# A change to a kernel

A Trainium2 kernel in raw Bass. Each change is traced through the code before it is run; then its result is given, and at the end why.

## The inputs

The reference program's inputs, by name, type and shape:

~~~text
L0_attn_x: float32 [4, 512, 128]
L0_attn_ln_g: float32 [128]
L0_attn_ln_b: float32 [128]
L0_attn_mh_g: float32 [8, 64]
L0_attn_mh_b: float32 [8, 64]
L0_attn_W_up_l: float32 [256, 128]
L0_attn_b_up_l: float32 [256]
L0_attn_W_up_r: float32 [512, 128]
L0_attn_b_up_r: float32 [512]
L0_attn_W_down: float32 [128, 512]
L0_attn_b_down: float32 [128]
L0_attn_conv_w: float32 [4]
L0_attn_conv_b: float32 []
L0_attn_W_skip: float32 [512, 256]
L0_attn_b_skip: float32 [512]
L0_attn_W_i: float32 [8, 256]
L0_attn_b_i: float32 [8]
L0_attn_W_f: float32 [8, 256]
L0_attn_b_f: float32 [8]
L0_attn_W_o: float32 [512, 256]
L0_attn_b_o: float32 [512]
L0_attn_W_q: float32 [512, 256]
L0_attn_b_q: float32 [512]
L0_attn_W_k: float32 [512, 256]
L0_attn_b_k: float32 [512]
L0_attn_W_v: float32 [512, 256]
L0_attn_b_v: float32 [512]
L0_ffn_w_router: float32 [128, 8]
L0_ffn_w1: float32 [8, 128, 512]
L0_ffn_b1: float32 [8, 512]
L0_ffn_w2: float32 [8, 512, 128]
L0_ffn_b2: float32 [8, 128]
~~~

## The kernel

This version passes the check below. Parts that the changes do not touch are left out, as marked.

~~~python
import math
from contextlib import ExitStack
import concourse.bass as bass
from concourse import mybir
F32 = mybir.dt.float32
F32R = mybir.dt.float32r
BF16 = mybir.dt.bfloat16
I32 = mybir.dt.int32
U32 = mybir.dt.uint32
ALU = mybir.AluOpType
ACT = mybir.ActivationFunctionType
AX_X = mybir.AxisListType.X
P = 128
D = 128
NT = 16
# ... lines 16 to 20 left out
FC = F // P
NBLK = NT + NE - 1
W1C = F + FC
SLOT = D + 1
RING = 4
H = 8
HD = 64
HID = H * HD
# ... lines 29 to 58 left out
        self.before = self.base + self.n
# ... lines 60 to 63 left out
def macaron(nc, x, consts, colpack, rowpack, w_router, w1, w2, b2, wul, wult, wurt, wqt, wkt, wskt, wvt, wot,
            wift, wdt, out):
    x_v = x.rearrange("(t p) d -> p t d", p=P)
    out_v = out.rearrange("(t p) d -> p t d", p=P)
    slots = [nc.dram_tensor(f"slots_{f}", [NBLK * P, SLOT], F32, kind="Internal").ap() for f in range(2)]
    by_token = [nc.dram_tensor(f"by_token_{f}", [NT * P + NBLK * P, D], F32, kind="Internal").ap() for f in range(2)]
    with ExitStack() as ctx:
# ... lines 71 to 75 left out
        with ExitStack() as first:
# ... lines 77 to 80 left out
            WQT, WKT, WSKT = (whole(name, [P, 2, HID]) for name in ("WQT", "WKT", "WSKT"))
# ... lines 82 to 86 left out
        with ExitStack() as second:
            second.enter_context(nc.sbuf_tensor("BEFORE_XN1", [P, NE * FC * D + 4 * HID], F32))
            XN1 = second.enter_context(nc.sbuf_tensor("XN1", [P, NT, SLOT], F32))
# ... lines 90 to 96 left out
        X = sb("X", [P, NT, D])
# ... lines 98 to 110 left out
        WDT = sb("WDT", [P, FC, D])
# ... lines 112 to 129 left out
        XN0 = sb("XN0", [P, NT, SLOT])
        XN = [XN0, XN1]
        XNT = sb("XNT", [P, 4, 512])
        ST = sb("ST", [P, NT, 6])
        LNA = sb("LNA", [P, 8, NT])
        EX = sb("EX", [P, NT, NE])
        OH = sb("OH", [P, NT, NE])
        RT = sb("RT", [P, 8, NT])
        TOTE = sb("TOTE", [P, NE, NT])
        INCL = sb("INCL", [P, NE, NT])
        RK = sb("RK", [P, NT, NE])
        CMP = sb("CMP", [P, NE, NT])
# ... lines 142 to 145 left out
        POS = sb("POS", [P, NT], U32)
        MHALF = sb("MHALF", [P, NT])
        XB = sb("XB", [P, RING, SLOT])
        IDX = sb("IDX", [P, RING], U32)
# ... lines 150 to 152 left out
        YB = sb("YB", [P, RING, D])
        QKT = sb("QKT", [P, 8, 512])
        QT, KT = QKT[:, 0:4, :], QKT[:, 4:8, :]
        FILL = QKT[:, :, :].rearrange("p a n -> p (a n)")[:, 0:NBLK * SLOT].rearrange("p (k w) -> p k w", w=SLOT)
# ... lines 157 to 206 left out
        x_loaded = [sem(f"x_loaded_{q}") for q in range(4)]
        first_loaded, consts_loaded, cols_loaded = sem("first_loaded"), sem("consts_loaded"), sem("cols_loaded")
        ffn_loaded, folds_loaded, attn_loaded = sem("ffn_loaded"), sem("folds_loaded"), sem("attn_loaded")
        router_sum, router_ready = sem("router_sum"), sem("router_ready")
        cleared, constants_cast = sem("cleared"), sem("constants_cast")
        counted, picks_ready = sem("counted"), sem("picks_ready")
        bif_scaled, bif_full, carry_ready = sem("bif_scaled"), sem("bif_full"), sem("carry_ready")
        fill_made, out_stored = sem("fill_made"), sem("out_stored")
        slots_filled = [sem(f"slots_filled_{f}") for f in range(2)]
        dve_step, pool_step = sem("dve_step"), sem("pool_step")
        def per_ffn(name):
            return [sem(f"{name}_{f}") for f in range(2)]
        def per_ffn_ring(name, n=RING):
            return [[sem(f"{name}_{f}_{i}") for i in range(n)] for f in range(2)]
        var_ready, rstd_ready, xn_ready = per_ffn("var_ready"), per_ffn("rstd_ready"), per_ffn("xn_ready")
        shift_ready = per_ffn("shift_ready")
        xt_full, xt_copied, logits_full = per_ffn("xt_full"), per_ffn("xt_copied"), per_ffn("logits_full")
        shifted, exp_ready, onehot_ready = per_ffn("shifted"), per_ffn("exp_ready"), per_ffn("onehot_ready")
        ranks_full, pos_ready, scattered = per_ffn("ranks_full"), per_ffn("pos_ready"), per_ffn("scattered")
        eid_ready, xb_loaded = per_ffn("eid_ready"), per_ffn_ring("xb_loaded")
        xbt_full, xbt_copied, w1_copied = per_ffn("xbt_full"), per_ffn("xbt_copied"), per_ffn("w1_copied")
        idx_copied = per_ffn("idx_copied")
        h_full, relu_act, relu_dve = per_ffn("h_full"), per_ffn("relu_act"), per_ffn("relu_dve")
        y_full, y_ready, y_sent = per_ffn("y_full"), per_ffn("y_ready"), per_ffn_ring("y_sent")
        y_loaded, ffn_done = per_ffn_ring("y_loaded"), per_ffn("ffn_done")
        folds_ready, fold_full, folds_split = sem("folds_ready"), sem("fold_full"), sem("folds_split")
        skip_bias_ready = sem("skip_bias_ready")
        attn_consts = sem("attn_consts")
        w2_loaded, w_high, w_low = sem("w2_loaded"), sem("w_high"), sem("w_low")
        xt_high, xc_high, xc_low = sem("xt_high"), sem("xc_high"), sem("xc_low")
        a_var, a_rstd, z_ready, u_ready = sem("a_var"), sem("a_rstd"), sem("z_ready"), sem("u_ready")
        ubd_ready = sem("ubd_ready")
        pj_full, pj_free = sem("pj_full"), [sem(f"pj_free_{i}") for i in range(2)]
        tr_full, tr_free = sem("tr_full"), sem("tr_free")
        tanh_ready, xc_ready, rows_ready = sem("tanh_ready"), sem("xc_ready"), sem("rows_ready")
        rth_ready, m3_ready = sem("rth_ready"), sem("m3_ready")
        dm_full, dm_free, st_full, pt_ready = sem("dm_full"), sem("dm_free"), sem("st_full"), sem("pt_ready")
        hv_full, hv_read, cs_ready, qs_ready = sem("hv_full"), sem("hv_read"), sem("cs_ready"), sem("qs_ready")
        cen_ready, sq_ready, hvar_ready = sem("cen_ready"), sem("sq_ready"), sem("hvar_ready")
        hn_ready, outg_ready = sem("hn_ready"), sem("outg_ready")
        PJ = bank[0:2]
        TR, DM = bank[2], bank[3]
        SB = bank[4:6]
        NB_ = bank[6:8]
        PJ_USES = ["z", "x0", "x1", "v0", "o0", "gates", "r0", "q0", "q1", "q2", "q3", "k0", "k1", "k2", "k3", "s0",
                   *(f"{what}{c}" for c in range(1, NC) for what in "vors")]
        NPJ = len(PJ_USES)
        TR_USES = ["k0", "k1", "u0", "k2", "u1", "o0", "d0", "k3", "u2", "o1", "d1", "o2", "d2", "o3", "d3"]
        NTR = len(TR_USES)
        def pj_bank(use):
            return PJ_USES.index(use) % 2
        def pj_full_at(b, use):
            return pj_full, b * NPJ + PJ_USES.index(use) + 1
        def pj_read_at(b, use):
            return pj_free[pj_bank(use)], b * (NPJ // 2) + PJ_USES.index(use) // 2 + 2
        DM_USES = ["carry", "columns", *(f"{what}{c}" for c in range(NC) for what in ("even", "odd", "state"))]
        NDM = len(DM_USES)
        def dm_full_at(b, use):
            return dm_full, b * NDM + DM_USES.index(use) + 1
        def dm_read_at(b, use):
            return dm_free, b * NDM + DM_USES.index(use) + 2
        def tr_at(b, use):
            return b * NTR + TR_USES.index(use) + 1
        def tr_read_at(b, use):
            return tr_free, tr_at(b, use) + 1
        def tr_full_at(b, use):
            return tr_full, tr_at(b, use)
        block = ctx.enter_context(nc.Block())
        def over_blocks(eng, turn):
            for j in range(RING):
                turn(j, j, 0)
            with eng.Fori(1, NBLK // RING) as n:
                for j in range(RING):
                    turn(RING * n + j, j, n)
            for j in range(NBLK % RING):
                turn(NBLK // RING * RING + j, j, NBLK // RING)
        GROUPS = [[(0, NT // 2), (NT // 2, NT)], [(0, NT - 4), (NT - 4, NT)]]
        TAIL = NBLK // RING * RING
        @block.sync
        def _(sp):
            for q in range(4):
                sp.dma_start(X[:, 4 * q:4 * q + 4, :], x_v[:, 4 * q:4 * q + 4, :]).then_inc(x_loaded[q], 16)
            sp.wait_ge(fill_made, 1)
            sp.dma_start(slots[0].rearrange("(k p) w -> p k w", p=P), FILL).then_inc(slots_filled[0], 16)
            sp.dma_start(COLS[:, :], colpack).then_inc(cols_loaded, 16)
            sp.dma_start(BROWS[0:1, :], rowpack[0:NBROW].unsqueeze(0)).then_inc(cols_loaded, 16)
            sp.dma_start(ROWS[:, :], rowpack[NBROW:NBROW + NROW].partition_broadcast(P)).then_inc(cols_loaded, 16)
            sp.dma_start(K[:, FIRST:], consts[:, FIRST:KEPT]).then_inc(consts_loaded, 16)
            sp.dma_start(W1[:, :, :], w1).then_inc(ffn_loaded, 16)
            sp.dma_start(W2[:, :, :, :], w2).then_inc(ffn_loaded, 16)
            sp.dma_start(B2[:, :, :], b2.partition_broadcast(P)).then_inc(ffn_loaded, 16)
            sp.dma_start(slots[1].rearrange("(k p) w -> p k w", p=P), FILL).then_inc(slots_filled[1], 16)
            for f in range(2):
                if f == 1:
                    sp.wait_ge(pj_full, NB * NPJ)
                    sp.dma_start(W2[:, :, :, :], w2).then_inc(w2_loaded, 16)
                def load_block(k, j):
                    sp.dma_start(XB[:, j, :], slots[f][bass.ds(k * P, P), :]).then_inc(xb_loaded[f][j], 16)
                def turn(k, j, n):
                    if isinstance(k, int) and k + RING >= NBLK:
                        return
                    sp.wait_ge(xbt_full[f], k + 1)
                    sp.wait_ge(idx_copied[f], k + 1)
                    load_block(k + RING, j)
                sp.wait_ge(scattered[f], 16 * NT)
                for j in range(RING):
                    load_block(j, j)
                with sp.Fori(0, TAIL // RING - 1) as n:
                    for j in range(RING):
                        turn(RING * n + j, j, n)
                for k in range(TAIL - RING, NBLK):
                    turn(k, k % RING, k // RING)
                for j in range(RING):
                    sp.wait_ge(y_sent[f][j], 16 * len(range(j, NBLK, RING)))
                if f == 0:
                    sp.wait_ge(slots_filled[1], 16)
                for q in range(4):
                    sp.dma_start(YG[:, 4 * q:4 * q + 4, :], by_token[f][512 * q:512 * (q + 1), :]
                                 .rearrange("(t p) d -> p t d", p=P)).then_inc(y_loaded[f][q], 16)
            for g in range(4):
                sp.wait_ge(ffn_done[1], 4 * g + 4)
                sp.dma_start(out_v[:, 4 * g:4 * g + 4, :], X[:, 4 * g:4 * g + 4, :]).then_inc(out_stored, 16)
            sp.wait_ge(out_stored, 64)
        @block.gpsimd
        def _(pool):
            g = nc.gpsimd
            step = Steps(pool, pool_step)
            step.did(g.memset(MHALF[:, :], -0.5))
            def count(at, pattern, base, per_partition):
                n = math.prod(num for _, num in pattern)
                return g.iota(IO[:, at:at + n], pattern, base=base, channel_multiplier=per_partition,
                              allow_small_or_imprecise_dtypes=True)
            step.did(count(0, [[0, 1]], 0, 1))
            step.did(count(1, [[-Q, 3]], -Q, 1))
            step.did(count(4, [[8, 3]], 8, 0))
            step.did(count(8, [[2, 4]], 0, 0))
            step.did(count(16, [[0, 4], [1, Q]], 0, 0))
            step.settle()
            count(144, [[1, NC], [0, H]], 0, 0).then_inc(counted, 1)
            step.did(g.memset(FILL, 0.0))
            step.settle()
            def rstd(f, group):
                lo, hi = GROUPS[f][group]
                pool.wait_ge(var_ready[f], group + 1)
                g.tensor_tensor(LNA[:, 5, lo:hi], LNA[:, 4, lo:hi], MHALF[:, lo:hi], ALU.pow).then_inc(rstd_ready[f], 1)
            def token_numbers(f):
                step.do(g.tensor_copy(XN[f][:, :, D], const("token")))
            def ffn(f):
                if f == 0:
                    pool.wait_ge(first_loaded, 32)
                    g.tensor_copy(FILL[:, :, D], const("fill")).then_inc(fill_made, 1)
                    rstd(0, 0)
                rstd(f, 1)
                if f == 0:
                    g.memset(ZB[:, :, :], 1.0)
                    g.memset(VX[:, :, :, :], 1.0).then_inc(cleared, 1)
                token_numbers(f)
                pool.wait_ge(slots_filled[f], 16)
                pool.wait_ge(pos_ready[f], 1)
                pool.wait_ge(xn_ready[f], NT)
                for t in range(NT):
                    g.indirect_dma_start(out=slots[f], out_offset=bass.IndirectOffsetOnAxis(ap=POS[:, t:t + 1], axis=0),
                                         in_=XN[f][:, t, :], in_offset=None).then_inc(scattered[f], 16)
                for k in range(NBLK):
                    j = k % RING
                    pool.wait_ge(y_ready[f], k + 1)
                    g.indirect_dma_start(out=by_token[f],
                                         out_offset=bass.IndirectOffsetOnAxis(ap=IDX[:, j:j + 1], axis=0),
                                         in_=YB[:, j, :], in_offset=None).then_inc(y_sent[f][j], 16)
            def norms(b):
                pool.wait_ge(a_var, b + 1)
                g.tensor_tensor(LA[:, 6:8, :], LA[:, 4:6, :], MHALF[:, 0:8].rearrange("p (i j) -> p i j", i=2),
                                ALU.pow).then_inc(a_rstd, 1)
            def add_bdown(b):
                pool.wait_ge(u_ready, b + 1)
                g.tensor_tensor(UB[:, :, :], UB[:, :, :],
                                row("bdown", D).unsqueeze(1).to_broadcast([P, 4, D]), ALU.add).then_inc(ubd_ready, 1)
            def head_norm(b, c):
                n = b * NC + c
                pool.wait_ge(hvar_ready, n + 1)
                step.do(g.tensor_tensor(HS[:, 3, :], HS[:, 2, :], MHALF[:, 0:H], ALU.pow))
                step.do(g.tensor_tensor(H2[:, :, :], H2[:, :, :],
                                        HS[:, 3, :].unsqueeze(2).to_broadcast([P, H, HD]), ALU.mult))
                step.do(g.tensor_tensor(H2[:, :, :], H2[:, :, :],
                                        row("mhg", HID).rearrange("p (h d) -> p h d", h=H), ALU.mult))
                pool.wait_ge(*pj_read_at(b, f"s{c}"))
                g.tensor_tensor(H2[:, :, :].rearrange("p h d -> p (h d)"), H2[:, :, :].rearrange("p h d -> p (h d)"),
                                SK[c], ALU.add).then_inc(hn_ready, 1)
            def sequence(b, last):
                if not last:
                    norms(b + 1)
                else:
                    rstd(1, 0)
                head_norm(b, 0)
                head_norm(b, 1)
                if not last:
                    add_bdown(b + 1)
                head_norm(b, 2)
                head_norm(b, 3)
            ffn(0)
            pool.wait_ge(cols_loaded, 48)
            norms(0)
            add_bdown(0)
            with pool.Fori(0, NB - 1) as b:
                step.loop(b, 3 * NC)
                sequence(b, False)
            step.looped(NB - 1)
            sequence(NB - 1, True)
            ffn(1)
        @block.scalar
        def _(act):
            a = nc.scalar
            act.dma_start(K[:, 0:FIRST], consts[:, 0:FIRST]).then_inc(first_loaded, 16)
            act.dma_start(WR[:, :], w_router).then_inc(first_loaded, 16)
            for dst, src in ((WULT[:, :], wult), (WURT[:, :], wurt), (WVT[:, :, :], wvt), (WOT[:, :, :], wot),
                             (WIFT[:, :, :], wift)):
                act.dma_start(dst, src).then_inc(folds_loaded, 16)
            for dst, src in ((WQT[:, :, :], wqt), (WKT[:, :, :], wkt), (WSKT[:, :, :], wskt), (WDT[:, :, :], wdt)):
                act.dma_start(dst, src).then_inc(attn_loaded, 16)
            def xn_channels(f, q):
                act.wait_ge(xt_full[f], q + 1)
                a.activation(XNT[:, q, :], bank[q % 2][:, :], ACT.Copy).then_inc(xt_copied[f], 1)
            def layer_norm(f, group):
                act.wait_ge(shift_ready[f], group + 1)
                for t in range(*GROUPS[f][group]):
                    a.activation(XN[f][:, t, 0:D], X[:, t, :], ACT.Identity, scale=LNA[:, 5, t:t + 1],
                                 bias=LNA[:, 6, t:t + 1]).then_inc(xn_ready[f], 1)
            def ffn(f):
                for q in range(3 * f, 4):
                    xn_channels(f, q)
                if f == 0:
                    layer_norm(0, 0)
                layer_norm(f, 1)
                act.wait_ge(shifted[f], 1)
                a.activation(EX[:, :, :], EX[:, :, :], ACT.Exp).then_inc(exp_ready[f], 1)
                if f == 0:
                    act.wait_ge(consts_loaded, 16)
                    a.activation(IDB[:, :], ident, ACT.Copy)
                    a.activation(MASKB[:, :], const("mask"), ACT.Copy)
                    act.wait_ge(picks_ready, 1)
                    a.activation(SELQ[:, :, :].rearrange("p c (h s) -> p (c h) s", h=H),
                                 PICK[:, :, :].rearrange("p c h -> p (c h)").unsqueeze(2).to_broadcast([P, NC * H, P]),
                                 ACT.Copy).then_inc(constants_cast, 1)
                    act.wait_ge(fold_full, 2)
                    a.activation(WCH[:, :], bank[5][:, 0:256], ACT.Copy).then_inc(w_high, 1)
                    act.wait_ge(fold_full, 4)
                    act.wait_ge(skip_bias_ready, 1)
                    for high, i in ((WURH, 6), (WVH, 7), (WOH, 4)):
                        a.activation(high[:, :], bank[i][:, :], ACT.Copy).then_inc(w_high, 1)
                def x_block(k, j):
                    act.wait_ge(xbt_full[f], k + 1)
                    a.activation(XBT[:, j % 2, :], bank[j % 2][:, 0:P], ACT.Copy).then_inc(xbt_copied[f], 1)
                def relu(k, j):
                    act.wait_ge(h_full[f], 2 * k + 1)
                    for c in range(2):
                        ins = a.activation(HT[:, j % 2, c, :], bank[2 + j % 2][:, c * P:(c + 1) * P], ACT.Relu,
                                           bias=W1R[:, j % 2, F + c:F + c + 1])
                    ins.then_inc(relu_act[f], 1)
                def turn(k, j, n):
                    if not (isinstance(k, int) and k + 2 >= NBLK):
                        x_block(k + 2, (j + 2) % RING)
                    if not (isinstance(k, int) and k + 1 >= NBLK):
                        relu(k + 1, (j + 1) % RING)
                x_block(0, 0)
                x_block(1, 1)
                relu(0, 0)
                over_blocks(act, turn)
            def head_in(b):
                act.wait_ge(*pj_full_at(b, "z"))
                a.activation(XTH[:, :], PJ[0][:, :], ACT.Copy).then_inc(xt_high, 1)
            def head_silu(b):
                act.wait_ge(xc_ready, b + 1)
                for j in range(2):
                    act.wait_ge(*pj_full_at(b, f"x{j}"))
                    i = pj_bank(f"x{j}")
                    a.activation(YH[:, j, :], PJ[i][:, :], ACT.Identity, scale=0.5, bias=HBX[:, j:j + 1])\
                     .then_inc(pj_free[i], 1)
                act.wait_ge(*pj_read_at(b, "x0"))
                act.wait_ge(*pj_read_at(b, "x1"))
                a.activation(TH, YH, ACT.Tanh).then_inc(tanh_ready, 1)
            def round_xc(b):
                act.wait_ge(xc_ready, b + 2)
                a.activation(XCH[:, :, :], XC[:, :, :], ACT.Copy).then_inc(xc_high, 1)
            def head_gates(b):
                act.wait_ge(*pj_full_at(b, "gates"))
                i = pj_bank("gates")
                a.activation(TIF[:, 1, :], PJ[i][:, P:2 * P], ACT.Tanh, scale=1.0 / CAP, bias=BIF[:, 1:2])
                a.activation(TIF[:, 0, :], PJ[i][:, 0:P], ACT.Tanh, scale=1.0 / CAP, bias=BIF[:, 0:1])\
                 .then_inc(pj_free[i], 1)
            def head_qk(b, m):
                use = f"q{m}" if m < 4 else f"k{m - 4}"
                act.wait_ge(*pj_full_at(b, use))
                i = pj_bank(use)
                a.activation(QKT[:, m, :], PJ[i][:, :], ACT.Identity, bias=col("bq", m)).then_inc(pj_free[i], 1)
            def head_columns(b):
                act.wait_ge(*dm_full_at(b, "columns"))
                cols = DM[:, 0:2 * P].rearrange("p (i c r) -> p i c r", i=2, c=NC)
                per_chunk = DM[:, 2 * P:2 * P + 2 * NC * NP_].rearrange("p (i c m) -> p i c m", i=2, c=NC)
                a.activation(AC[:, :, :], cols[:, 0, :, 0:H], ACT.Copy)
                a.activation(EW[:, :, :], cols[:, 1, :, 0:H], ACT.Exp)
                a.activation(MINB[:, :, :], per_chunk[:, 1], ACT.Copy)
                a.activation(DEC[:, :, :], per_chunk[:, 0], ACT.Exp).then_inc(dm_free, 1)
                act.wait_ge(*dm_read_at(b, "columns"))
            def take(b, c, what):
                act.wait_ge(*pj_full_at(b, f"{what}{c}"))
                i = pj_bank(f"{what}{c}")
                if what == "v":
                    a.activation(VX[:, c % 2, :, 0:HD], PJ[i][:, :].rearrange("p (h d) -> p h d", h=H), ACT.Copy)\
                        .then_inc(pj_free[i], 1)
                elif what == "o":
                    a.activation(OT[:, c % 2, :], PJ[i][:, :], ACT.Tanh, scale=0.5).then_inc(pj_free[i], 1)
                elif what == "r":
                    a.activation(RTH[:, :], PJ[i][:, :], ACT.Tanh, scale=0.5).then_inc(rth_ready, 1)
                else:
                    a.activation(SK[c], PJ[i][:, :], ACT.Copy).then_inc(pj_free[i], 1)
            def decays(b, c, hf):
                n = b * NC + c
                act.wait_ge(pt_ready, 2 * n + 1)
                act.wait_ge(*dm_full_at(b, f"{('even', 'odd')[hf]}{c}"))
# ... lines 526 to 591 left out
            def split_weights():
                act.wait_ge(y_full[0], NBLK)
                act.wait_ge(attn_consts, 1)
                act.wait_ge(attn_loaded, 64)
                for high, weights, scale in ((WQH, WQT, 1.0), (WKH, WKT, HD ** -0.5), (WSKH, WSKT, 1.0)):
# ... lines 597 to 616 left out
        def _(pe):
# ... lines 618 to 645 left out
            def ffn(f):
# ... lines 647 to 703 left out
                def turn(k, j, n):
                    e = pe.value_load(EID[0:1, bass.ds(k, 1)], min_val=0, max_val=NE - 1)
# ... lines 706 to 724 left out
            def head_z(b):
                pe.wait_ge(z_ready, b + 1)
                dst = pj_wait(b, "z")
                for j in range(4):
                    ins = t_.transpose(dst[:, j * P:(j + 1) * P], ZB[:, j, :], ident)
# ... lines 730 to 736 left out
            def head_gates(b):
                pe.wait_ge(xc_ready, b + 2)
                dst = pj_wait(b, "gates")
                for w in (1, 0):
                    for j in range(2):
                        for c in range(NC):
                            ins = mm(dst[c * Q:(c + 1) * Q, w * P:(w + 1) * P], WIF4[:, j, w, :],
# ... lines 744 to 749 left out
            def head_qk(b, high, low, name, between=None):
                if name == "q":
                    pe.wait_ge(xc_low, b + 1)
                for m in range(4):
                    if m == 1 and between:
                        between()
                    dst = pj_wait(b, f"{name}{m}")
                    for j in range(2):
                        at = slice(m * P, (m + 1) * P)
                        ins = mm3(dst[:, :], (high[:, j, at], low[:, j, at]), (XCH[:, j, :], XCL[:, j, :]),
                                  j == 0, j == 1)
                    ins.then_inc(pj_full, 1)
            def head_columns(b):
                pe.wait_ge(rows_ready, b + 1)
                dst = dm_wait(b, "columns")
                for i in range(2):
                    t_.transpose(dst[:, i * P:(i + 1) * P], AG[:, i, :], ident)
                mm(dst[:, 2 * P:2 * P + 2 * NC * NP_], DECLQ[:, :], GM[:, :, :].rearrange("p i n -> p (i n)"))\
                    .then_inc(dm_full, 1)
            def k_tokens(b, c):
                dst = tr_wait(b, f"k{c}")
                for m in range(4):
                    ins = t_.transpose(dst[:, m * P:(m + 1) * P], KT[:, m, c * P:(c + 1) * P], ident)
                ins.then_inc(tr_full, 1)
            def project(b, c, what):
# ... lines 775 to 780 left out
                dst = pj_wait(b, f"{what}{c}")
                if what == "s":
                    mm(dst[:, :], ONESR[:, :], SKIPB[:, :], True, False)
                for n, (x_, w_) in enumerate(parts):
                    ins = mm3(dst[:, :], x_, w_, what != "s" and n == 0, n == len(parts) - 1)
# ... lines 786 to 821 left out
            def to_state(b, c):
                pe.wait_ge(*pj_read_at(b, f"v{c}"))
                pe.wait_ge(*tr_read_at(b, f"k{c}"))
                dst = tr_wait(b, f"u{c}")
                for h in range(H):
                    rows = slice((h % 2) * HD, (h % 2 + 1) * HD)
                    ins = mm(dst[rows, (h // 2) * 65:(h // 2 + 1) * 65], KW[:, c % 2, h, :], VX[:, c % 2, h, :])
# ... lines 829 to 837 left out
            def transpose_out(b, c):
                pe.wait_ge(outg_ready, b * NC + c + 2)
                dst = tr_wait(b, f"o{c}")
                for m in range(4):
                    ins = t_.transpose(dst[:, m * P:(m + 1) * P], OUT[:, m * P:(m + 1) * P], ident)
                ins.then_inc(tr_full, 1)
            def down_out(b, c):
                dst = tr_wait(b, f"d{c}")
                for m in range(4):
                    ins = mm(dst[:, 0:D], OUTT[:, m, :], WDT[:, m, :], m == 0, m == 3)
# ... lines 848 to 928 left out
        def _(dve):
# ... lines 930 to 967 left out
            def ffn(f):
# ... lines 969 to 976 left out
                logits = bank[3][:, 0:NT * NE].rearrange("p (t e) -> p t e", e=NE)
                do(v.tensor_reduce(RT[:, 0, :], logits, AX_X, ALU.max))
                do(v.tensor_tensor(OH[:, :, :], logits, bc(RT[:, 0, :], [P, NT, NE]), ALU.is_equal))
                rev = const("rev").unsqueeze(1).to_broadcast([P, NT, NE])
                do(v.tensor_tensor(OH[:, :, :], OH[:, :, :], rev, ALU.mult))
                do(v.tensor_reduce(RT[:, 1, :], OH[:, :, :], AX_X, ALU.max))
                v.tensor_tensor(OH[:, :, :], rev, bc(RT[:, 1, :], [P, NT, NE]), ALU.is_equal)\
# ... lines 984 to 989 left out
                do(v.tensor_tensor(CMP[:, :, :], bc(INCL[:, :, NT - 1], [P, NE, NT]),
                                   const("thr").unsqueeze(1).to_broadcast([P, NE, NT]), ALU.is_gt))
# ... lines 992 to 995 left out
                do(v.scalar_tensor_tensor(out=INCL[:, :, :], in0=bc(EB[:, 2, :], [P, NE, NT]), scalar=float(P),
# ... lines 997 to 1002 left out
                do(v.tensor_tensor(EX[:, :, :], logits, bc(RT[:, 0, :], [P, NT, NE]), ALU.subtract))
                v.tensor_tensor(EX[:, :, :], EX[:, :, :], bc(LNA[:, 5, :], [P, NT, NE]), ALU.mult)\
# ... lines 1005 to 1020 left out
                def copy_idx(k, j):
                    dve.wait_ge(xbt_full[f], k + 1)
                    if not (isinstance(k, int) and k < RING):
                        dve.wait_ge(y_sent[f][j], 4 * (k - j))
                    v.tensor_copy(IDX[:, j:j + 1], XB[:, j, D:D + 1]).then_inc(idx_copied[f], 1)
                def copy_w1(k, j):
                    e = dve.value_load(EID[0:1, bass.ds(k, 1)], min_val=0, max_val=NE - 1)
# ... lines 1028 to 1038 left out
                def add_b2(k, j):
                    dve.wait_ge(y_full[f], k + 1)
                    v.tensor_tensor(YB[:, j, :], bank[6 + j % 2][:, 0:D], B2R[:, j, :], ALU.add).then_inc(y_ready[f], 1)
# ... lines 1042 to 1156 left out
            def norm_moments(b):
                for j in range(4):
                    did(v.bn_stats(SA[:, j, :], X[:, bass.ds(b * 4 + j, 1), :].rearrange("p a d -> p (a d)")))
# ... lines 1160 to 1163 left out
                xs = X[:, bass.ds(b * 4, 4), :]
# ... lines 1165 to 1170 left out
            def add_u(b):
                xs = X[:, bass.ds(b * 4, 4), :]
                dve.wait_ge(ubd_ready, b + 1)
                do(v.tensor_tensor(xs, xs, UB[:, :, :], ALU.add))
            def low_weights():
                dve.wait_ge(w_high, 5)
                did(v.tensor_tensor(WQL[:, :, :], WQT[:, :, :], WQH[:, :, :].bitcast(F32), ALU.subtract))
                dve.wait_ge(w_high, 6)
                did(v.scalar_tensor_tensor(out=WKL[:, :, :], in0=WKT[:, :, :], scalar=HD ** -0.5,
                                           in1=WKH[:, :, :].bitcast(F32), op0=ALU.mult, op1=ALU.subtract))
                dve.wait_ge(w_high, 7)
                did(v.tensor_tensor(WSKL[:, :, :], WSKT[:, :, :], WSKH[:, :, :].bitcast(F32), ALU.subtract))
# ... lines 1183 to 1289 left out
            def update_x(b, c):
                dve.wait_ge(*tr_full_at(b, f"d{c}"))
                t = X[:, bass.ds(b * 4 + c, 1), :].rearrange("p a d -> p (a d)")
# ... lines 1293 to 1360 left out
def _shape_constants(np):
# ... lines 1362 to 1370 left out
    for part in range(3):
        k[32 * part:32 * part + H, CONST["sel"][0]:CONST["sel"][0] + H * P] = -np.repeat(np.eye(H), P, axis=1)
# ... lines 1373 to 1375 left out
    put("thr", np.tile(P * np.arange(NT), (P, 1)))
    put("fill", NT * P + P * np.arange(NBLK)[None, :] + p)
    put("token", P * np.arange(NT)[None, :] + p)
    put("blk", np.tile(np.arange(24), (P, 1)))
    put("reset", np.tile(np.arange(S) % P != 0, (P, 1)))
    put("reset16", np.tile(np.arange(NE * NT) % NT != 0, (P, 1)))
    return k
def kernel(**inputs):
# ... lines 1384 to 1404 left out
    w1 = np.concatenate([a["f_w1"].transpose(1, 0, 2), a["f_b1"].reshape(NE, FC, P).transpose(2, 0, 1)], axis=2)
    arrays = {
        "x": a["x"].reshape(NT * P, D), "consts": _shape_constants(np), "colpack": cols, "rowpack": rows,
        "w_router": a["f_w_router"], "w1": w1, "w2": a["f_w2"].reshape(NE, FC, P, D).transpose(2, 0, 1, 3),
        "b2": a["f_b2"], "wul": a["W_up_l"].reshape(2, P, D).transpose(1, 0, 2),
        "wult": np.concatenate([np.zeros((P, 3), np.float32), a["W_up_l"].T], axis=1), "wurt": a["W_up_r"].T,
        "wqt": kmajor(a["W_q"]), "wkt": kmajor(a["W_k"]), "wskt": kmajor(a["W_skip"]), "wvt": kmajor(a["W_v"]),
        "wot": kmajor(a["W_o"]), "wift": gates, "wdt": kmajor(a["W_down"]),
# ... lines 1413 to 1418 left out
    args.append(nc.dram_tensor("out", (NT * P, D), F32, kind="ExternalOutput").ap())
# ... lines 1420 to 1422 left out
~~~

## The check

Each version is built for the chip and then run in the instruction-level simulator with its race detector on. The run must end, and the outputs must be finite and agree with the reference within bounds. A version can fail by a data race, a semaphore race, a deadlock, NaN or inf, wrong values, a read of memory that it has not written, or a refusal by the build. The simulator fills memory that was never written with NaN and refuses most reads of bytes that still belong to an earlier tile.

## Change 1, to the kernel above

~~~diff
--- before.py
+++ after.py
@@ -370,9 +370,15 @@
                 for k in range(NBLK):
                     j = k % RING
                     pool.wait_ge(y_ready[f], k + 1)
-                    g.indirect_dma_start(out=by_token[f],
+                    if f == 0:
+                        g.indirect_dma_start(out=by_token[f],
                                          out_offset=bass.IndirectOffsetOnAxis(ap=IDX[:, j:j + 1], axis=0),
                                          in_=YB[:, j, :], in_offset=None).then_inc(y_sent[f][j], 16)
+                    else:
+                        g.indirect_dma_start(out=out,
+                                         out_offset=bass.IndirectOffsetOnAxis(ap=IDX[:, j:j + 1], axis=0),
+                                         in_=YB[:, j, :], in_offset=None, bounds_check=NT * P - 1, oob_is_err=False,
+                                         compute_op=ALU.add).then_inc(y_sent[f][j], 16)
             def norms(b):
                 pool.wait_ge(a_var, b + 1)
                 g.tensor_tensor(LA[:, 6:8, :], LA[:, 4:6, :], MHALF[:, 0:8].rearrange("p (i j) -> p i j", i=2),
~~~

### Trace

1. The diff has one hunk, in `ffn(f)` on gpsimd.
   - For `f == 0` the scatter to `by_token[f]` is unchanged.
   - For `f == 1` the destination becomes `out`, with `bounds_check=NT * P - 1`, `oob_is_err=False` and `compute_op=ALU.add`. It still reads `YB[:, j, :]` and `IDX[:, j:j + 1]`, and still increments `y_sent[1][j]` by 16.
   - No other line changes: the loads from `by_token[f]` and the final stores to `out_v` stay.

2. Are the operands legal? The DMA is issued from gpsimd, and the Trainium skill's DMA page ties accumulation during DMA to exactly that engine (SWDGE). Source and destination are both fp32: `YB` is `[P, RING, D]`, and `out` is declared `(NT * P, D)`, so row width 128 matches. `IDX` is U32 with one index per partition. No printed line makes this a build refusal.

3. Do indices stay legal? `POS` scatters token rows into slots, and `XN[f][:, :, D]` holds `token` = P*t + p, so real rows carry 0..2047. Empty slots carry `fill` = 2048 + 128*k + p. The bound is 16*128 - 1 = 2047. A real row passes and every filler row, from 2048 up, is dropped without an error.
   - In the old form fillers landed in the tail of `by_token`, which has `NT * P + NBLK * P` rows. `out` has no such tail, and the bound covers that.

4. Could two accumulates lose an addition? The skill warns that duplicate indices, or an unordered accumulate to the same bytes, lose updates. Each token number is placed once per FFN by the `NT` scatters of `XN[f][:, t, :]`. Blocks k=0, k=1, a middle k=9 and the last k=NBLK-1 therefore name disjoint real rows. Nothing printed makes a row repeat, so two blocks in flight do not meet in one row.

5. Do the semaphores still count? Ring slot j gets 16 per turn: after k=0, `y_sent[1][0]` is 16; after k=4 it is 32. SP waits for `16 * len(range(j, NBLK, RING))`, the same total. `copy_idx` waits `4 * (k - j)`: for k=4, j=0 that is 16, and for k=9, j=1 it is 32, two completions of slot 1. `IDX` reuse is thus guarded by full completion. No wait is left without its increments.

6. What does the accumulate read in `out`? An accumulating DMA reads its destination first. The only printed plain writer of `out` is `sp.dma_start(out_v[:, 4 * g:4 * g + 4, :], X[:, 4 * g:4 * g + 4, :])`, after `sp.wait_ge(ffn_done[1], 4 * g + 4)`. On SP's program that stands behind all `y_sent[1]` waits, so every accumulate comes before the first store. The base for row 0 is not X but whatever `out` held at the start. If that is the NaN fill, the first scatter at k=0 already meets it. The initial content of an external output is not printed.

7. Who writes `by_token[1]` now? Two destinations existed through one line, `out=by_token[f]`; it now runs only for f=0. The tensor is `kind="Internal"`, created without data. Yet SP still executes for f=1, q=0: `YG[:, 0:4, :]` from `by_token[1][0:512, :]`, and the same for 512..1024, 1024..1536 and 1536..2048. All 2048 rows read have no printed writer. The simulator's fill there is NaN, so `YG` becomes NaN in every element.

8. Does that NaN reach an output? The DVE lines that consume `YG` and raise `ffn_done[1]` are left out, and the diff does not alter them. The `ffn_done[1]` waits before storing X fit an addition of the loaded rows into X, but that instruction is not visible. In any case the load itself carries NaN into SBUF.

9. Could the accumulated rows rescue the result? The final X stores cover all four groups of `out` after the accumulates finished, since SP passed the `y_sent` waits. They overwrite every accumulated row. The order also closes a race between store and accumulate. Even with a clean `out` base, the second FFN's contribution would be lost and X would depend on the unwritten `by_token[1]`.

10. Weighing: index range, semaphore totals and row overlap hold. The accumulate onto an unprepared `out` may meet NaN first; the read of `by_token[1]` is certain on every schedule. Both have the same root, DRAM bytes never written. The forecast is a non-finite value on the way to the output. A report naming the unwritten read itself is the nearest alternative.

Verdict before the run: it produces NaN or inf (chance of passing: 2 in 100).

### Result

The version produced NaN or inf.

~~~text
NonfiniteError: by_token_1 has 65536 nan elements, 100%
~~~

## Trying a fix

Step 7 found it: the 65536 NaNs are the first 512 x 128 load from `by_token[1]`. The repair must make that name `out`, where the rows now land, and zero `out` beforehand, since step 6's base is unprepared; likely DVE still gates `YG`, so its addition must stay.

~~~diff
--- before.py
+++ after.py
@@ -67,5 +67,5 @@
     out_v = out.rearrange("(t p) d -> p t d", p=P)
     slots = [nc.dram_tensor(f"slots_{f}", [NBLK * P, SLOT], F32, kind="Internal").ap() for f in range(2)]
-    by_token = [nc.dram_tensor(f"by_token_{f}", [NT * P + NBLK * P, D], F32, kind="Internal").ap() for f in range(2)]
+    by_token = [nc.dram_tensor("by_token_0", [NT * P + NBLK * P, D], F32, kind="Internal").ap(), out]
     with ExitStack() as ctx:
         def sb(name, shape, dt=F32):
@@ -297,4 +297,5 @@
             sp.dma_start(B2[:, :, :], b2.partition_broadcast(P)).then_inc(ffn_loaded, 16)
             sp.dma_start(slots[1].rearrange("(k p) w -> p k w", p=P), FILL).then_inc(slots_filled[1], 16)
+            sp.dma_start(out_v, FILL[:, 0:NT, 0:D]).then_inc(out_stored, 16)
             for f in range(2):
                 if f == 1:
@@ -321,4 +322,5 @@
                 if f == 0:
                     sp.wait_ge(slots_filled[1], 16)
+                    sp.wait_ge(out_stored, 16)
                 for q in range(4):
                     sp.dma_start(YG[:, 4 * q:4 * q + 4, :], by_token[f][512 * q:512 * (q + 1), :]
@@ -327,5 +329,5 @@
                 sp.wait_ge(ffn_done[1], 4 * g + 4)
                 sp.dma_start(out_v[:, 4 * g:4 * g + 4, :], X[:, 4 * g:4 * g + 4, :]).then_inc(out_stored, 16)
-            sp.wait_ge(out_stored, 64)
+            sp.wait_ge(out_stored, 80)
         @block.gpsimd
         def _(pool):
@@ -363,4 +365,6 @@
                 token_numbers(f)
                 pool.wait_ge(slots_filled[f], 16)
+                if f == 1:
+                    pool.wait_ge(out_stored, 16)
                 pool.wait_ge(pos_ready[f], 1)
                 pool.wait_ge(xn_ready[f], NT)
~~~

`FILL[:, 0:NT, 0:D]` holds zeros, so each accumulate leaves its row in `out`, and the loads read it back before the final stores. The new DMA reads `QKT`'s bytes, hence SP's added wait before attention; `out_stored` now totals 80. The remaining risk is a race report between unordered accumulates, whose row indices are known only at run time, or a left-out use of `by_token`. Both look less likely than a pass. Chance of passing: 77 in 100.

The patched version passed the check.

The run confirms that `by_token[1]` now has a writer before its loads; the patched version was not run on a chip. It cures the fault and keeps the accumulating, bounded scatter, but each row is added to zero and not to X, so `out` serves as a staging buffer. The zero store was not tested alone. That DVE gates `YG` is a guess at left-out lines. That SP's added wait holds back attention's first write of `QKT` also rests on left-out lines, which must tie attention to the loads of `YG` in the first pass.

## Why change 1 failed

The deciding rule comes from the code and from the check's statement that unwritten memory holds NaN: a wait on `y_sent[f][j]` shows that some scatter finished, not that it wrote the tensor loaded next. Before the change, the scatter of token rows 0 to 2047 to `by_token[f]` protected the load in both passes.

A chip would be harmed too: the load would take whatever HBM held, and the accumulated rows in `out` would be overwritten by the later `out_v` stores of X. The second pass's results are therefore lost. How those wrong values look on a chip is not run.

The trace in hindsight. The forecast was right, and step 7 decided it.

Step 6 left open whether `out` itself starts as NaN. Its accumulates precede the load, yet the message names only `by_token_1`, so that doubt did not produce the failure; what `out` held stays unprinted, and the patched version zeroes it first. Step 9's overwriting stores remain in the patched version, but they did no harm in the run: SP issues the loads of `YG` from `out` first, and no race was reported. That `ffn_done[1]` waits for those loads rests on left-out DVE lines. Step 8 rested on the left-out DVE lines that use `YG`; the result did not need them. The message names the source of the load and the size of one load, so it does not show that NaN reached `YG`, as steps 7 and 8 expected. Step 4's disjoint rows still carry weight, because the accumulates of different blocks are not all ordered among themselves.

To carry over. When a DMA is given a new destination but keeps its semaphore, list every remaining load of the old destination and every later plain write of the new one; a satisfied wait does not show that the old buffer was filled. Where the DMA accumulates, also find what prepares the new destination.
